# A change to a kernel

A Trainium2 kernel in Tile. Each change is traced through the code before it is run; then its result is given, and at the end why.

## The inputs

From the reference program:

~~~python
kernel_name = 'mk_gps_d4_gnn_r8_0fbc34'
~~~

The reference program's inputs, by name, type and shape:

~~~text
x: float32 [1250, 512]
src: int32 [20000]
dst: int32 [20000]
L0_gnn_W: float32 [512, 512]
L0_gnn_b: float32 [512]
L0_mix_ln1_g: float32 [2, 512]
L0_mix_ln1_b: float32 [2, 512]
L0_mix_ln2_g: float32 [2, 512]
L0_mix_ln2_b: float32 [2, 512]
L0_mix_Wq: float32 [2, 512, 512]
L0_mix_bq: float32 [2, 512]
L0_mix_Wk: float32 [2, 512, 512]
L0_mix_bk: float32 [2, 512]
L0_mix_Wv: float32 [2, 512, 512]
L0_mix_bv: float32 [2, 512]
L0_mix_Wo: float32 [2, 512, 512]
L0_mix_bo: float32 [2, 512]
L0_mix_proj: float32 [2, 256, 64]
L0_mix_W1: float32 [2, 512, 2048]
L0_mix_b1: float32 [2, 2048]
L0_mix_W2: float32 [2, 2048, 512]
L0_mix_b2: float32 [2, 512]
L0_ffn_gate_w: float32 [8, 512]
L0_ffn_w1: float32 [8, 512, 128]
L0_ffn_b1: float32 [8, 128]
L0_ffn_w2: float32 [8, 128, 512]
L0_ffn_b2: float32 [8, 512]
L0_ffn_sw1: float32 [512, 512]
L0_ffn_sb1: float32 [512]
L0_ffn_sw2: float32 [512, 512]
L0_ffn_sb2: float32 [512]
L1_gnn_W_l: float32 [512, 512]
L1_gnn_b_l: float32 [512]
L1_gnn_W_r: float32 [512, 512]
L1_gnn_gamma: float32 [512]
L1_gnn_beta: float32 [512]
L1_mix_norm_w: float32 [1, 1, 512]
L1_mix_w_qkv: float32 [512, 1536]
L1_mix_mem_kv: float32 [2, 8, 64, 8]
L1_mix_w_out: float32 [512, 512]
L1_mix_b_out: float32 [512]
L1_mix_out_norm_w: float32 [1, 1, 512]
L1_ffn_gw1: float32 [512, 256]
L1_ffn_gb1: float32 [256]
L1_ffn_gw2: float32 [256, 8]
L1_ffn_gb2: float32 [8]
L1_ffn_we1: float32 [8, 512, 1024]
L1_ffn_be1: float32 [8, 1024]
L1_ffn_we2: float32 [8, 1024, 512]
L1_ffn_be2: float32 [8, 512]
L2_gnn_W1: float32 [512, 512]
L2_gnn_b1: float32 [512]
L2_gnn_W2: float32 [512, 512]
L2_gnn_b2: float32 [512]
L2_mix_Wqkv: float32 [1536, 512]
L2_mix_Wout: float32 [512, 512]
L2_mix_bout: float32 [512]
L2_ffn_gate_w: float32 [512, 8]
L2_ffn_w1: float32 [8, 512, 256]
L2_ffn_w2: float32 [8, 256, 256]
L2_ffn_w3: float32 [8, 256, 512]
L2_ffn_n1: float32 [8, 256]
L2_ffn_n2: float32 [8, 256]
L3_gnn_W: float32 [512, 512]
L3_gnn_b: float32 [512]
L3_mix_W_v: float32 [512, 512]
L3_mix_W_theta: float32 [512, 512]
L3_ffn_gate_w: float32 [8, 512]
L3_ffn_w1: float32 [8, 512, 256]
L3_ffn_b1: float32 [8, 256]
L3_ffn_w2: float32 [8, 256, 512]
L3_ffn_b2: float32 [8, 512]
~~~

## The kernel

This version passes the check below. Parts that the changes do not touch are left out, as marked.

~~~python
from contextlib import ExitStack
import concourse.bass as bass
import concourse.tile as tile
from concourse import mybir
from concourse._compat import with_exitstack
from concourse.masks import make_identity
F32 = mybir.dt.float32
F16 = mybir.dt.float16
BF16 = mybir.dt.bfloat16
I32 = mybir.dt.int32
AF = mybir.ActivationFunctionType
OP = mybir.AluOpType
AX = mybir.AxisListType
T = 1250
D = 512
P = 128
NT, TP = 10, 125
NC = D // P
CH = [(0, 500), (500, 500), (1000, 250)]
H, C = 8, 64
E = 8
NB = 256
NE = 20000
EC = NE // TP
# ... lines 25 to 44 left out
def gps_d4_kernel(ctx: ExitStack, tc: tile.TileContext, a: dict, out: bass.AP):
# ... lines 46 to 50 left out
    wpool = ctx.enter_context(tc.tile_pool(name="wpool", bufs=3))
    dram = ctx.enter_context(tc.tile_pool(name="dram", bufs=1, space=bass.MemoryType.DRAM))
    psum = ctx.enter_context(tc.tile_pool(name="psum", bufs=8, space=bass.MemoryType.PSUM))
    x = None
    AT = None
# ... lines 56 to 106 left out
    def copy(o, i):
        turn[0] += 1
        if turn[0] % 2:
            nc.vector.tensor_copy(o, i)
        else:
            nc.scalar.copy(o, i)
    def bank():
        return psum.tile([P, 512], F32, tag="ps", name="ps")
    def load_w(src, n=D, engine=None):
# ... lines 116 to 119 left out
    def row_bc(src, n=D):
        r = S.small.tile([P, D], F32, tag="row", name="row")
# ... lines 122 to 127 left out
    def tok(t):
        return slice(t * TP, (t + 1) * TP)
# ... lines 130 to 135 left out
    def transposed(src):
        ps = bank()
        for c in range(NC):
            nc.tensor.transpose(ps[:, tok(c)], src[:, fea(c)], ident[:TP, :TP])
        return ps[:, :NC * TP].rearrange("p (c t) -> p c t", t=TP)
    def ln_stats(src):
        st = S.small.tile([TP, NT, 6], F32, tag="st", name="st")
        mv = S.small.tile([TP, NT, 2], F32, tag="mv", name="mv")
        for t in range(NT):
            nc.vector.bn_stats(st[:, t, :], src[:, t, :])
# ... lines 146 to 148 left out
        nc.vector.reciprocal(rstd, rstd)
        return mv, rstd
    def ln_tile(o, src, mv, rstd, t):
        nc.vector.tensor_scalar(o, src[:, t, :], mv[:, t, 0:1], rstd[:, t:t + 1],
                                op0=OP.subtract, op1=OP.mult)
    def ln_one(o, src, t, between=lambda: None):
        st = S.small.tile([TP, 6], F32, tag="st1", name="st1", bufs=4)
        nc.vector.bn_stats(st, src[:, t, :])
# ... lines 157 to 160 left out
        nc.vector.reciprocal(mv[:, 2:3], mv[:, 2:3])
        nc.vector.tensor_scalar(o, src[:, t, :], mv[:, 0:1], mv[:, 2:3], op0=OP.subtract, op1=OP.mult)
        return mv
    def ln_both(pool):
        xn = nat(pool, "xn")
        xnT = trn(pool, "xnT")
        mv, rstd = ln_stats(x)
        for t in range(NT):
            ln_tile(xn[:, t, :], x, mv, rstd, t)
            copy(xnT[:, :, tok(t)], transposed(xn[:, t, :]))
        return xn, xnT
    def ln_T(pool, src=None, gb=None):
        src = x if src is None else src
        xT = trn(pool, "xnT")
        mv, rstd = ln_stats(src)
        for t in range(NT):
            z = S.small.tile([TP, D], F32, tag="z", name="z")
            ln_tile(z, src, mv, rstd, t)
            ps = transposed(z)
            if gb is None:
                copy(xT[:, :, tok(t)], ps)
# ... lines 182 to 184 left out
    def ln_rows(pool, rows, then):
        xT = trn(pool, "xnT")
        for t in range(NT):
# ... lines 188 to 192 left out
            nc.vector.reciprocal(mv[:, 2:3], mv[:, 2:3])
            z = pool.tile([TP, D], F32, tag="z", name="z", bufs=5)
            nc.vector.tensor_scalar(z, x[:, t, :], mv[:, 0:1], mv[:, 2:3], op0=OP.subtract, op1=OP.mult)
            move(nc.sync, rows[tok(t), :], z)
            nc.scalar.copy(xT[:, :, tok(t)], transposed(z))
            then(xT, t)
        return xT
    def add_row(dst, row, engine=None):
        for t in range(NT):
            (engine or nc.gpsimd).tensor_tensor(dst[:, t, :], dst[:, t, :], row[:TP, :], op=OP.add)
    def add_to(dst, ps):
        nc.vector.tensor_tensor(dst, ps, dst, op=OP.add)
# ... lines 205 to 208 left out
    def top2(sc):
        r = []
        for i in range(2):
# ... lines 212 to 216 left out
            first = S.small.tile([TP, NT], F32, tag="first", name="first")
            nc.vector.tensor_reduce(first, eq, AX.X, OP.max)
            oh = S.small.tile([TP, NT, E], F32, tag=f"oh{i}", name=f"oh{i}")
            nc.vector.tensor_tensor(oh, rev, bc(first, E), op=OP.is_equal)
            r += [m, oh]
            if i == 0:
                rest = S.small.tile([TP, NT, E], F32, tag="rest", name="rest")
                nc.vector.scalar_tensor_tensor(rest, oh, -3e38, sc, op0=OP.mult, op1=OP.add)
                sc = rest
        return r
    def softmax8(lg):
# ... lines 228 to 230 left out
        nc.vector.tensor_tensor(s, lg, bc(m, E), op=OP.subtract)
        nc.scalar.activation(s, s, AF.Exp)
        nc.vector.tensor_reduce(m, s, AX.X, OP.add)
        nc.vector.reciprocal(m, m)
        nc.vector.tensor_tensor(s, s, bc(m, E), op=OP.mult)
        return s
    def choice_weights(m1, m2, soft):
        w1 = S.small.tile([TP, NT], F32, tag="w1", name="w1")
        w2 = S.small.tile([TP, NT], F32, tag="w2", name="w2")
        if soft:
            nc.vector.tensor_tensor(w2, m2, m1, op=OP.subtract)
            nc.scalar.activation(w2, w2, AF.Exp)
            nc.vector.tensor_scalar(w1, w2, 1.0, None, op0=OP.add)
            nc.vector.reciprocal(w1, w1)
            nc.vector.tensor_tensor(w2, w2, w1, op=OP.mult)
        else:
# ... lines 247 to 249 left out
            nc.vector.reciprocal(s, s)
# ... lines 251 to 253 left out
    def place(tmp, n_, m1, oh1, m2, oh2, soft=True, aside=lambda n: None):
# ... lines 255 to 263 left out
        ps = bank()
# ... lines 265 to 269 left out
        aside(3)
# ... lines 271 to 286 left out
        v.tensor_tensor(q[:, 0, :], end[:, 1, :], n[:, 1, :], op=OP.subtract)
        v.tensor_scalar(q[:, 0, :], q[:, 0, :], 2.0 * SL, None, op0=OP.mult)
        v.tensor_scalar(q[:, 1, :], n[:, 1, :], 2.0 * SL, None, op0=OP.mult)
        v.tensor_tensor(q[:, 2, :], end[:, 0, :], n[:, 0, :], op=OP.subtract)
# ... lines 291 to 297 left out
        slot = sm("r_slot", [TP, NT, E])
        v.tensor_tensor(slot, rank[:, :NT, :], q_(0), op=OP.add)
        v.tensor_tensor(slot, slot, single, op=OP.add)
# ... lines 301 to 320 left out
        ps = bank()
# ... lines 322 to 343 left out
        def weights():
            rest = sm("r_rest", [TP, 2, NT])
            v.tensor_copy(rest[:, 0, :], w1)
            v.tensor_copy(rest[:, 1, :], w2)
            piece = sm("r_piece", [TP, 3, 2, NT], BF16)
            for k in range(3):
                v.tensor_copy(piece[:, k], rest)
                if k < 2:
                    v.tensor_tensor(rest, rest, piece[:, k], op=OP.subtract)
# ... lines 353 to 362 left out
    class Experts:
        def __init__(self, pool, rows, idx, exi, weights, rare, ahead=2, bufs=6):
# ... lines 365 to 385 left out
        def start(self):
            for _ in range(self.ahead):
                self.fetch()
        def each(self, first, last):
            for n in range(first, last):
# ... lines 391 to 400 left out
    def by_feature(pool, xg):
        xgT = pool.tile([P, NC, 2 * SL], F32, tag="xgT", name="xgT", bufs=2)
        for j, g in enumerate(xg):
# ... lines 404 to 408 left out
    def put(pool, ps, i, scale, bias=None):
        y = pool.tile([SL, D], F32, tag="y", name="y", bufs=3)
        if bias is None:
            nc.scalar.mul(y, ps, scale)
        else:
            nc.vector.tensor_tensor(y, ps, bias, op=OP.add)
            nc.scalar.mul(y, y, scale)
        nc.scalar.dma_start(yd[i * SL:(i + 1) * SL, :], y)
    yd = dram.tile([NTI * SL, D], F32, name="yd")
    slots = [const.tile([TP, 2 * NT], I32, name=f"slots{n}") for n in range(4)]
    def arrive(pool, n, t, k):
# ... lines 420 to 422 left out
        tc.keep_in_program_order(nc.vector.tensor_tensor(x[:, t, :], x[:, t, :], y, op=OP.add))
    def arrive_normed(n, place, use):
        with tc.tile_pool(name="came", bufs=1) as pool:
# ... lines 426 to 430 left out
    class Gate:
# ... lines 432 to 434 left out
        def tile(self, xT, t):
            at = t % 4
            if at == 0:
                self.ps = bank()
            mm(self.ps[:E, tok(at)], [(self.gw[:, c, :], xT[:, c, tok(t)]) for c in range(self.kc)])
            if at == 3 or t == NT - 1:
                o = (t - at) * TP
                nc.vector.tensor_copy(self.T[:, o:o + (at + 1) * TP], self.ps[:E, :(at + 1) * TP])
        def logits(self):
            ps = bank()
            for t in range(NT):
                nc.tensor.transpose(ps[:TP, t * E:(t + 1) * E], self.T[:, tok(t)], ident[:E, :E])
# ... lines 447 to 449 left out
    def load_gate(src):
        k = src.shape[0] // P
        g = S.small.tile([P, NC, E], F32, tag="gw", name="gw")
        nc.sync.dma_start(g[:, :k, :], src.rearrange("(c p) e -> p c e", p=P))
        return g
    def expert_row(pool, src, e):
        r = pool.tile([P, D], F32, tag="erow", name="erow", bufs=3)
        nc.sync.dma_start(r, src[bass.ds(e, 1), :].to_broadcast([P, D]))
# ... lines 458 to 475 left out
    inv_in = None
    heavy = const.tile([1, 1], I32, name="heavy")
    EG = 10
    NEG = EC // EG
    adj = dram.tile([T * T + P, 1], F32, name="adj")
    class Graph:
        def __init__(self, pool, first, x):
            self.pool = pool
            self.next = 0
            nc.vector.tensor_scalar(first, x[:, 7:, :].rearrange("p t d -> p (t d)")[:, :T], 3e38, 0.0,
                                    op0=OP.is_gt, op1=OP.is_lt)
            for t in range(NT):
                move(nc.gpsimd, adj[t * TP * T:(t + 1) * TP * T, :].rearrange("(p d) o -> p (d o)", d=T), first)
            nc.gpsimd.dma_start(adj[T * T:T * T + TP, :], first[:, 0:1])
            n = RARE * SL // 8
            for k in range(8):
                r = (NTI - RARE) * SL + k * n
                nc.gpsimd.dma_start(yd[r:r + n, :], first[:n, :D])
            self.count = pool.tile([TP, EC], F32, name="count")
            self.cell = pool.tile([TP, EC], I32, name="cell")
        def start(self, z):
            pool = self.pool
            with tc.tile_pool(name="edges", bufs=1) as ep:
                half = EC // 2
                ei = ep.tile([half, 2, 2, TP], I32, name="ei")
                for k, n in enumerate(("src", "dst")):
# ... lines 502 to 505 left out
                self.keys = dram.tile([EC, TP], F32, name="keys")
                nc.sync.dma_start(self.keys.rearrange("(p c) e -> p (c e)", c=2), kf.rearrange("p c e -> p (c e)"))
# ... lines 508 to 517 left out
            nc.vector.tensor_scalar(self.off, self.key, self.waste, None, op0=OP.subtract)
# ... lines 519 to 524 left out
        def add(self):
# ... lines 526 to 530 left out
            row = pool.tile([TP, EG, TP], F32, tag="keyrow", name="keyrow", bufs=2)
            at = slice(g * EG, (g + 1) * EG)
            k = self.keys[at, :]
            row_in = bass.AP(tensor=k.tensor, offset=k.offset, ap=[[0, TP], [1, EG * TP]])
            move(nc.sync, row.rearrange("p j e -> p (j e)"), row_in)
            n = self.count[:, at]
            for j in range(EG):
                same = pool.tile([TP, TP], F32, tag="same", name="same", bufs=2)
                nc.vector.scalar_tensor_tensor(same, row[:, j, :], self.key[:, g * EG + j:g * EG + j + 1], self.mask,
                                               op0=OP.is_equal, op1=OP.mult, accum_out=n[:, j:j + 1])
            m = pool.tile([TP, EG], F32, tag="first", name="first", bufs=2)
# ... lines 542 to 546 left out
        def fetch(self, pool):
            nonlocal AT, inv_in
            ap = ctx.enter_context(tc.tile_pool(name="adjacency", bufs=1, side="right"))
            AT = ap.tile([TP, NT, T], BF16, name="AT")
            inv_in = ap.tile([P, T], F32, name="inv_in")
            self.into = pool.tile([TP, T], F32, name="into")
            for t in range(NT):
                at = pool.tile([TP, T], F32, tag="at", name="at", bufs=2)
                move(nc.gpsimd, at, adj[t * TP * T:(t + 1) * TP * T, :].rearrange("(p d) o -> p (d o)", d=T))
                nc.vector.tensor_copy(AT[:, t, :], at)
# ... lines 557 to 561 left out
        def degrees(self):
# ... lines 563 to 565 left out
            nc.tensor.transpose(ps[:1, :TP], most, ident[:TP, :TP])
            one = S.small.tile([1, 1], F32, tag="one", name="one")
            nc.vector.tensor_reduce(one, ps[:1, :TP], AX.X, OP.max)
            nc.vector.tensor_scalar(heavy, one, 256.0, None, op0=OP.is_gt)
            ps = bank()
            for d in range(NT):
                mm(ps[:TP, d:d + 1], [(self.into[:, tok(d)], ones[:TP, 0:1])])
            nc.vector.tensor_copy(degI, ps[:TP, :NT])
            for c0, cn in CH:
                ps = bank()
                mm(ps[:, :cn], [(ones[:TP, :], self.into[:, c0:c0 + cn])])
                nc.vector.tensor_scalar(inv_in[:, c0:c0 + cn], ps[:, :cn], 1.0, None, op0=OP.max)
            nc.vector.reciprocal(inv_in, inv_in)
    def inv_sqrt_deg(deg):
        r = S.small.tile([TP, NT], F32, tag="dis", name="dis")
# ... lines 581 to 589 stand in the diff
    def gather(d, rows):
        ps = bank()
        mm(ps[:TP, :], [(AT[:, s, tok(d)], rows[:, s, k, :]) for s in range(NT) for k in range(3)])
        return ps[:TP, :]
    def gather_T(f, c0, cn, rows):
        ps = bank()
        mm(ps[:, :cn], [(rows[:, s, k, fea(f)], AT[:, s, c0:c0 + cn]) for s in range(NT) for k in range(3)])
        return ps[:, :cn]
    def over(rows, by_node, use):
        some = nc.values_load(heavy[0:1, 0:1], min_val=0, max_val=1)
        with tc.If(some > 0):
            with tc.tile_pool(name="over", bufs=1) as pool:
                for c0, cn in CH:
                    ds = tiles_of(c0, cn)
                    ps = [bank() for _ in range(len(ds) if by_node else NC)]
                    for s in range(NT):
                        at = pool.tile([TP, 500], F32, tag="at", name="at", bufs=2)
                        nc.sync.dma_start(at[:, :cn], adj[s * TP * T:(s + 1) * TP * T, :]
                                          .rearrange("(p d) o -> p (d o)", d=T)[:, c0:c0 + cn])
                        lo = pool.tile([TP, 500], BF16, tag="lo", name="lo", bufs=2)
                        nc.vector.tensor_tensor(lo[:, :cn], at[:, :cn], AT[:, s, c0:c0 + cn], op=OP.subtract)
                        for k in range(3):
                            flags = dict(start=(s == 0 and k == 0), stop=(s == NT - 1 and k == 2))
                            if by_node:
                                for (_, o), b in zip(ds, ps):
                                    nc.tensor.matmul(b[:TP, :], lo[:, o:o + TP], rows[:, s, k, :], **flags)
                            else:
                                for f, b in enumerate(ps):
                                    nc.tensor.matmul(b[:, :cn], rows[:, s, k, fea(f)], lo[:, :cn], **flags)
                    if by_node:
                        for (d, _), b in zip(ds, ps):
                            use(d, b[:TP, :])
                    else:
                        for f, b in enumerate(ps):
                            use(f, c0, cn, b[:, :cn])
    soon = {}
    def gained(xT, t, ps, gb):
        g, b, k = gb
        for c in range(NC):
            if c % 2:
                nc.scalar.activation(xT[:, c, tok(t)], ps[:, c, :], AF.Identity, bias=col(b, k + c), scale=col(g, k + c))
            else:
                nc.vector.tensor_scalar(xT[:, c, tok(t)], ps[:, c, :], col(g, k + c), col(b, k + c),
                                        op0=OP.mult, op1=OP.add)
    def l0_front(pool, x0, xn, hs):
# ... lines 635 to 638 left out
        before = None
        for t in range(NT + 1):
            if t < NT:
                mv = ln_one(xn[:, t, :], x0, t)
# ... lines 643 to 645 left out
                nc.vector.reciprocal(r[:, 1:2], r[:, 1:2])
                z = S.small.tile([TP, D], F32, tag="z", name="z")
                nc.vector.tensor_scalar(z, xn[:, t, :], r[:, 1:2], None, op0=OP.mult)
                xnT = S.small.tile([P, NC, TP], F32, tag="xnTt", name="xnTt")
                nc.scalar.copy(xnT, transposed(xn[:, t, :]))
                gained(yT, t, transposed(z), ("L0_mix_ln1_g", "L0_mix_ln1_b", 0))
                nc.gpsimd.tensor_tensor(xn[:, t, :], xn[:, t, :], bo[:TP, :], op=OP.add)
            if before is not None:
                u, m = before
                ps = bank()
                mm(ps[:TP, :], [(m[:, c, :], w[:, c, :]) for c in range(NC)])
                nc.vector.tensor_tensor(hs[:, u, :], ps[:TP, :], b[:TP, :], op=OP.add)
            before = t, xnT
        return yT, z
# ... lines 660 to 671 stand in the diff
            nc.vector.tensor_tensor(x[:, t, :], x[:, t, :], u, op=OP.add)
            nc.gpsimd.tensor_tensor(x[:, t, :], x[:, t, :], xn[:, t, :], op=OP.add)
    NORM = 64.0 ** -0.25
    RATIO = 256.0 ** -0.5
    def l0_attention(pool, i, xm, yT=None, aside=lambda: None):
        if yT is None:
            yT = ln_T(pool, xm, ("L0_mix_ln1_g", "L0_mix_ln1_b", 4 * i))
            add_row(xm, row_bc(a["L0_mix_bo"][i]), nc.vector)
        pj = S.small.tile([P, NB], F32, tag="pj", name="pj", bufs=1)
        nc.sync.dma_start(pj[0:C, :], a["L0_mix_proj"][i])
        nc.sync.dma_start(pj[C:P, :], a["L0_mix_proj"][i])
        cx = pool.tile([P, H, 2, C + 1], F32, tag="cx", name="cx")
        def proj_T(w, c, c0, cn, o, b):
            ps = bank()
            mm(ps[:, :cn], [(w[:, k, fea(c)], yT[:, k, c0:c0 + cn]) for k in range(NC)])
            nc.vector.tensor_scalar(o, ps[:, :cn], col(b, 4 * i + c), NORM, op0=OP.add, op1=OP.mult)
        with tc.tile_pool(name=f"kv{i}", bufs=1) as kp:
            v = kp.tile([TP, NT, H, C + 1], F32, tag="v", name="v")
# ... lines 690 to 692 left out
            wk = load_w(a["L0_mix_Wk"][i])
            tiny = S.small.tile([P, P], F32, tag="tiny", name="tiny", bufs=1)
            nc.vector.memset(tiny, 1e-4 * RATIO)
            floor = kp.tile([P, H, C + 1], F32, tag="floor", name="floor")
            def values():
                for t in range(NT):
                    ps = bank()
                    mm(ps[:TP, :], [(yT[:, c, tok(t)], wv[:, c, :]) for c in range(NC)])
# ... lines 701 to 706 left out
            def keys(c):
                kT = kp.tile([P, T], F32, tag="kT", name="kT", bufs=2)
                for c0, cn in CH:
                    proj_T(wk, c, c0, cn, kT[:, c0:c0 + cn], "L0_mix_bk")
                half = S.small.tile([TP, NT, 2], F32, tag="half", name="half")
                ps = bank()
                for c0, cn in CH:
                    sq = kp.tile([P, 500], F32, tag="sq", name="sq", bufs=2)
                    nc.scalar.activation(sq[:, :cn], kT[:, c0:c0 + cn], AF.Square)
                    for t, o in tiles_of(c0, cn):
                        mm(ps[:TP, 2 * t:2 * t + 2], [(sq[:, o:o + TP], halves)])
                nc.vector.tensor_copy(half, ps[:TP, :2 * NT].rearrange("p (t h) -> p t h", h=2))
                return kT, half
            def dashes(kT, low, t0):
                ex = kp.tile([TP, 2, 2, NB], F32, tag="ex", name="ex", bufs=7)
                ps = [bank() for _ in range(2)]
                for u in range(2):
                    for j in range(2):
                        hp = slice(j * C, (j + 1) * C)
                        mm(ps[j][:TP, u * NB:(u + 1) * NB], [(kT[hp, tok(t0 + u)], pj[hp, :])])
# ... lines 727 to 733 left out
            def weighted(c, low, half):
# ... lines 735 to 748 left out
                for j in range(2):
                    nc.scalar.activation(f[:, j, :], f[:, j, :], AF.Exp, bias=ng[:, j:j + 1], scale=-1.0)
                    w = kp.tile([TP, NT, C + 1], F32, tag=f"vw{j}", name=f"vw{j}", bufs=2)
# ... lines 752 to 754 left out
            class Context:
                def __init__(self, c, vw, ex):
                    self.c, self.vw, self.ex = c, vw, ex
                    self.ps = [bank() for _ in range(2)]
# ... lines 759 to 764 left out
                def end(self):
                    for j in range(2):
                        ct = kp.tile([C + 1, NB], F32, tag="ct", name="ct", bufs=2)
                        nc.scalar.copy(ct, self.ps[j][:C + 1, :NB])
# ... lines 769 to 777 left out
            aside()
            kT, half = keys(0)
            for c in range(NC):
# ... lines 781 to 788 left out
                aside()
# ... lines 790 to 792 left out
                if c + 1 < NC:
                    kT, half = keys(c + 1)
# ... lines 795 to 798 left out
        with tc.tile_pool(name=f"q{i}", bufs=1) as qp:
            wq = load_w(a["L0_mix_Wq"][i])
            wo = load_w(a["L0_mix_Wo"][i])
# ... lines 802 to 823 left out
            def mixed(t, qf):
                qfT = qp.tile([P, H, 2, TP], F32, tag="qfT", name="qfT", bufs=2)
                for h in range(0, H, 2):
                    ps = bank()
                    for k in range(4):
                        nc.tensor.transpose(ps[:, tok(k)], qf[:, h + k // 2, (k % 2) * P:(k % 2 + 1) * P],
# ... lines 830 to 834 left out
                for g in range(2):
# ... lines 836 to 841 left out
                    nc.vector.reciprocal(rd[:, 4 * g:4 * g + 4], pv[:, :, C])
# ... lines 843 to 845 left out
                copy(oT, transposed(ov.rearrange("p h c -> p (h c)")))
                ps = bank()
                mm(ps[:TP, :], [(oT[:, c, :], wo[:, c, :]) for c in range(NC)])
                add_to(xm[:, t, :], ps[:TP, :])
            before = None
            for c0, cn in CH:
# ... lines 852 to 856 left out
                for t, o in tiles_of(c0, cn):
# ... lines 858 to 860 left out
                    aside()
                    before = t, qf
            mixed(*before)
    def l0_mlp(pool, i, xm):
        yT = ln_T(pool, xm, ("L0_mix_ln2_g", "L0_mix_ln2_b", 4 * i))
        add_row(xm, row_bc(a["L0_mix_b2"][i]), nc.vector)
        with tc.tile_pool(name=f"mlp{i}", bufs=1) as mp:
# ... lines 868 to 872 left out
    def layer0_mixers():
# ... lines 874 to 876 left out
        with tc.tile_pool(name="l0a", bufs=1) as pool:
            xn = nat(pool, "xn")
            hs = nat(pool, "hs")
            with tc.tile_pool(name="l0n", bufs=1) as lp:
# ... lines 881 to 884 left out
                yT, z = l0_front(pool, x0, xn, hs)
                graph.start(z)
            for i in range(2):
                if i == 0:
                    l0_attention(pool, i, xn, yT, graph.add)
                else:
                    l0_attention(pool, i, xn)
                if i == 0:
                    while graph.next < NEG:
                        graph.add()
                    l0_mlp(pool, i, xn)
                else:
                    gscope.close()
                    x = ctx.enter_context(tc.tile_pool(name="rows", bufs=1, side="right")).tile([TP, NT, D], F32, name="x")
                    with tc.tile_pool(name="fetch", bufs=1) as fp:
                        graph.fetch(fp)
                        load_x(nc.gpsimd, x)
                        l0_mlp(pool, i, xn)
                        graph.degrees()
            with tc.tile_pool(name="gnn", bufs=1) as gp:
                l0_gnn(gp, hs, xn)
# ... lines 906 to 915 left out
    def layer0_ffn():
        DF = 128
        rows = dram.tile([T, D], F32, name="rows0")
        with tc.tile_pool(name="l0o", bufs=1) as op:
            def weights(e, n):
                w1 = op.tile([P, NC, DF], F32, tag="w1", name="w1", bufs=4)
                nc.sync.dma_start(w1, a["L0_ffn_w1"][bass.ds(e, 1), :, :].rearrange("o (c p) f -> p (o c) f", p=P))
                b1 = op.tile([P, 1], F32, tag="b1", name="b1", bufs=4)
                nc.sync.dma_start(b1, a["cols"][:, bass.ds(e + COL["L0_ffn_b1"], 1)])
                w2 = op.tile([P, D], F32, tag="w2", name="w2", bufs=4)
                nc.sync.dma_start(w2, a["L0_ffn_w2"][bass.ds(e, 1), :, :].rearrange("o f h -> f (o h)"))
# ... lines 927 to 930 left out
            def shared():
                hs = {}
                def hidden(c0, cn):
                    hs[c0] = op.tile([P, NC, 500], F32, tag="shT", name="shT", bufs=2)
                    for f in range(NC):
                        ps = bank()
                        mm(ps[:, :cn], [(sw1[:, c, fea(f)], xT[:, c, c0:c0 + cn]) for c in range(NC)])
                        nc.scalar.activation(hs[c0][:, f, :cn], ps[:, :cn], AF.Relu, bias=col("L0_ffn_sb1", f))
                        yield
                def output(c0, cn):
                    for t, o in tiles_of(c0, cn):
                        ps = bank()
                        mm(ps[:TP, :], [(hs[c0][:, k, o:o + TP], sw2[:, k, :]) for k in range(NC)])
# ... lines 944 to 948 left out
            def pieces(n):
                for _ in range(n):
                    next(shared, None)
            shared = shared()
            with tc.tile_pool(name="l0b", bufs=1) as pool:
                gate = Gate(pool, load_gate(a["L0_ffn_gate_w"]))
                for t in range(NT + 1):
                    if t < NT:
                        z = pool.tile([TP, D], F32, tag="z", name="z", bufs=5)
                        ln_one(z, x, t)
                        move(nc.sync, rows[tok(t), :], z)
                        nc.scalar.copy(xT[:, :, tok(t)], transposed(z))
# ... lines 961 to 964 left out
                idx, exi, slot_weights = place(pool, 3, m1, oh1, m2, oh2, soft=False, aside=pieces)
# ... lines 966 to 970 left out
            with tc.tile_pool(name="l0e", bufs=1) as pool:
                def use(_, loads):
                    for tiles, (w1, b1, w2, b2), xg in loads:
# ... lines 974 to 980 left out
                        for j, t in enumerate(tiles):
# ... lines 982 to 989 left out
    class LinearAttention:
# ... lines 991 to 993 left out
        def q_start(self, pool, t, wq):
            ps = bank()
            mm(ps[:TP, :], [(self.xT[:, c, tok(t)], wq[:, c, :]) for c in range(NC)])
# ... lines 997 to 1000 left out
            nc.vector.tensor_tensor(q, pv, bc(m, C), op=OP.subtract)
# ... lines 1002 to 1006 left out
            nc.vector.reciprocal(m, m)
            nc.vector.tensor_tensor(q, q, bc(m, C), op=OP.mult)
            return q
        def q_end(self, pool, q):
            qT = pool.tile([P, NC, TP], F32, tag="qT", name="qT", bufs=3)
            nc.scalar.copy(qT, transposed(q.rearrange("p h c -> p (h c)")))
# ... lines 1013 to 1022 left out
        def v_tile(self, v, t, wv):
            ps = bank()
            mm(ps[:TP, :], [(self.xT[:, c, tok(t)], wv[:, c, :]) for c in range(NC)])
            if self.rs is None:
                nc.scalar.copy(v[:, t, :], ps[:TP, :])
            else:
                nc.scalar.mul(v[:, t, :], ps[:TP, :], self.rs[:, t:t + 1])
        def v_mem(self):
# ... lines 1031 to 1036 left out
            nc.scalar.copy(self.mv, ps[:NMEM, :])
        def k_start(self, kp, c, wk, row):
            nk = T if self.mem is None else T + NMEM
            kT = kp.tile([P, T + NMEM], F32, tag="kT", name="kT", bufs=2)
            for c0, cn in CH:
                ps = bank()
                mm(ps[:, :cn], [(wk[:, k, fea(c)], self.xT[:, k, c0:c0 + cn]) for k in range(NC)])
                if row is None:
                    nc.scalar.copy(kT[:, c0:c0 + cn], ps[:, :cn])
                else:
                    nc.vector.tensor_tensor(kT[:, c0:c0 + cn], ps[:, :cn], row[:, c0:c0 + cn], op=OP.mult)
# ... lines 1048 to 1052 left out
            nc.vector.reciprocal(m[:, 1:2], m[:, 1:2])
# ... lines 1054 to 1056 left out
        def k_end(self, kp, c, kT, m, v, wo):
            kn = kp.tile([TP, NT, P], F32, tag="kn", name="kn", bufs=1)
            for t0 in range(0, NT, 4):
                k = min(4, NT - t0)
                ps = bank()
                for j in range(k):
                    nc.tensor.transpose(ps[:TP, fea(j)], kT[:, tok(t0 + j)], ident)
                copy(kn[:, t0:t0 + k, :], ps[:TP, :k * P].rearrange("p (t d) -> p t d", d=P))
            pairs = [(v[:, t, fea(c)], kn[:, t, :]) for t in range(NT)]
            if self.mem is not None:
# ... lines 1067 to 1069 left out
                copy(km, ps[:NMEM, :P])
                pairs.append((self.mv[:, fea(c)], km))
            ps = bank()
            mm(ps[:, :P], pairs)
            cb = S.small.tile([P, P], F32, tag="cb", name="cb")
            nc.vector.memset(cb, 0.0)
            for j in range(2):
                b = slice(j * C, (j + 1) * C)
                nc.vector.tensor_copy(cb[b, b], ps[b, b])
            ps = bank()
            mm(ps, [(cb, wo[:, c, :])])
            nc.scalar.mul(self.mix[:, c, :], ps, m[:, 1:2])
        def keys(self, kp, wk, row, v, wo):
            last = None
            for c in range(NC):
                k = self.k_start(kp, c, wk, row)
                if c:
                    self.k_end(kp, c - 1, *last, v, wo)
                last = k
            self.k_end(kp, NC - 1, *last, v, wo)
    def layer1_mixers():
        scales = dram.tile([T, 1], F32, name="scales")
        with tc.tile_pool(name="l1x", bufs=1) as pool:
            xn = nat(pool, "n1")
            xnT = trn(pool, "xnT")
            wv, wk, wo = soon["L1"]
            rs = S.small.tile([TP, NT], F32, tag="rs", name="rs", bufs=1)
            att = LinearAttention(pool, xnT, 64.0 ** -0.5, rs, a["L1_mix_mem_kv"])
            v = nat(pool, "n2")
            def turn(t, _, mv):
                n = S.small.tile([TP, 1], F32, tag="norm", name="norm", bufs=3)
                nc.scalar.activation(n, mv[:, 1:2], AF.Sqrt, scale=float(D))
                nc.vector.tensor_scalar(n, n, mv[:, 2:3], 1e-12, op0=OP.mult, op1=OP.max)
                nc.vector.reciprocal(rs[:, t:t + 1], n)
                nc.scalar.copy(xnT[:, :, tok(t)], transposed(xn[:, t, :]))
                if t:
                    att.v_tile(v, t - 1, wv)
            arrive_normed(3, lambda _, t: xn[:, t, :], turn)
            att.v_tile(v, NT - 1, wv)
            for t in range(NT):
                tc.keep_in_program_order(nc.gpsimd.tensor_tensor(x[:, t, :], x[:, t, :], xn[:, t, :], op=OP.add))
            nc.sync.dma_start(scales.rearrange("(t p) o -> p (t o)", p=TP), rs)
            wr = load_w(a["L1_gnn_W_r"])
            att.v_mem()
            rows = pool.tile([TP, NT, 3, D], BF16, name="n3")
            for t in range(NT):
                thirds(pool, xn[:, t, :], rows[:, t])
            with tc.tile_pool(name="l1k", bufs=1) as kp:
                row = kp.tile([P, T], F32, name="row")
                nc.sync.dma_start(row, bass.AP(tensor=scales.tensor, offset=scales.offset, ap=[[0, P], [1, T]]))
                att.keys(kp, wk, row, v, wo)
            wl = load_w(a["L1_gnn_W_l"])
            wq = normed_w(0, norm_gain())
            mT = pool.tile([P, NC, T], F32, tag="n2", name="mT")
            for f in range(NC):
                for c0, cn in CH:
                    nc.vector.tensor_tensor(mT[:, f, c0:c0 + cn], gather_T(f, c0, cn, rows), inv_in[:, c0:c0 + cn], op=OP.mult)
            def more(f, c0, cn, ps):
                nc.vector.tensor_tensor(ps, ps, inv_in[:, c0:c0 + cn], op=OP.mult)
                add_to(mT[:, f, c0:c0 + cn], ps)
            over(rows, False, more)
            hT = pool.tile([P, NC, T], F32, tag="n1", name="hT")
            for f in range(NC):
# ... lines 1133 to 1144 left out
                nc.vector.reciprocal(g[:, 0:1], g[:, 0:1])
                nc.vector.tensor_tensor(g[:, 0:1], g[:, 0:1], col("L1_gnn_gamma", f), op=OP.mult)
                nc.vector.tensor_tensor(g[:, 1:2], mv[:, 0:1], g[:, 0:1], op=OP.mult)
                nc.vector.tensor_tensor(g[:, 1:2], col("L1_gnn_beta", f), g[:, 1:2], op=OP.subtract)
# ... lines 1149 to 1152 left out
            def turned_back(t):
                ps = bank()
                for c in range(NC):
                    nc.tensor.transpose(ps[:TP, fea(c)], hT[:, c, tok(t)], ident)
                add_to(x[:, t, :], ps[:TP, :])
            def use(t, rows):
# ... lines 1159 to 1165 left out
                nc.vector.reciprocal(n, n)
# ... lines 1167 to 1169 left out
            with tc.tile_pool(name="l1o", bufs=1) as op:
                att.out(op, wq, use)
    def layer1_ffn():
        KH = 8
        rows = dram.tile([T, D], F32, name="rows1")
        with tc.tile_pool(name="l1o", bufs=1) as op:
            c0 = COL["L1_ffn_be1"]
            late = []
            def weights(e, n):
                pools = [wpool] * 3 + [op] if n % 2 == 0 and n < experts.often else [late[0]] * 4
                w = [p.tile([P, NC, D], F32, tag="w", name="w", bufs={wpool: 3, op: 1}.get(p, 4)) for p in pools]
                for u in range(2):
                    nc.sync.dma_start(w[u], a["L1_ffn_we1"][bass.ds(e, 1), :, u * D:(u + 1) * D]
                                      .rearrange("o (c p) h -> p (o c) h", p=P))
                b1 = op.tile([P, KH], F32, tag="b1", name="b1", bufs=3)
                nc.sync.dma_start(b1, a["cols"][:, bass.ds(e * KH + c0, KH)])
                for u in range(2):
                    nc.sync.dma_start(w[2 + u], a["L1_ffn_we2"][bass.ds(e, 1), u * D:(u + 1) * D, :]
                                      .rearrange("o (k p) d -> p (o k) d", p=P))
                return w[0:2], b1, w[2:4], expert_row(op, a["L1_ffn_be2"], e)
            with tc.tile_pool(name="l1b", bufs=1) as pool:
# ... lines 1191 to 1194 left out
                def then(xT, t):
                    for q0, cn in CH:
# ... lines 1197 to 1202 left out
                        for t, _ in tiles_of(q0, cn):
# ... lines 1204 to 1212 left out
            with tc.tile_pool(name="l1e", bufs=1) as pool:
                late.append(pool)
                def use(_, loads):
                    for tiles, (w1, b1, w2, b2), xg in loads:
# ... lines 1217 to 1223 left out
                        for j, t in enumerate(tiles):
# ... lines 1225 to 1230 left out
    def layer2_mixers():
        with tc.tile_pool(name="l2x", bufs=1) as pool:
            xn = nat(pool, "n1")
            xnT = trn(pool, "xnT")
            wv, wk, wo = soon["L2"]
            att = LinearAttention(pool, xnT, 1.0)
            v = nat(pool, "n2")
            def turn(t, *_):
                nc.scalar.copy(xnT[:, :, tok(t)], transposed(xn[:, t, :]))
                if t:
                    att.v_tile(v, t - 1, wv)
            arrive_normed(0, lambda _, t: xn[:, t, :], turn)
            att.v_tile(v, NT - 1, wv)
            row = S.small.tile([P, D], F32, tag="bias", name="bias", bufs=1)
            r1, r2 = row_bc(a["L2_mix_bout"]), row_bc(a["L2_gnn_b2"])
            nc.gpsimd.tensor_tensor(row, r1, r2, op=OP.add)
            rows = pool.tile([TP, NT, 3, D], BF16, name="n3")
            for t in range(NT):
                thirds(pool, xn[:, t, :], rows[:, t])
            wq = load_w(a["L2_mix_Wqkv"][:, :D])
            w1, w2 = load_w(a["L2_gnn_W1"]), load_w(a["L2_gnn_W2"])
            with tc.tile_pool(name="l2k", bufs=1) as kp:
                att.keys(kp, wk, None, v, wo)
            with tc.tile_pool(name="l2o", bufs=1) as op:
                def use(t, rows):
                    add_to(x[:, t, :], rows)
                    nc.gpsimd.tensor_tensor(x[:, t, :], x[:, t, :], row[:TP, :], op=OP.add)
                att.out(op, wq, use)
            sT = pool.tile([P, NC, T], F32, tag="n2", name="sT")
            for f in range(NC):
                for c0, cn in CH:
                    nc.vector.tensor_tensor(sT[:, f, c0:c0 + cn], gather_T(f, c0, cn, rows), xnT[:, f, c0:c0 + cn], op=OP.add)
            over(rows, False, lambda f, c0, cn, ps: add_to(sT[:, f, c0:c0 + cn], ps))
            with tc.tile_pool(name="l2g", bufs=1) as gp:
                ffn_unit(gp, sT, w1, w2, AF.Relu, lambda f: col("L2_gnn_b1", f), plain_finish(x))
    def rsqrt(pool, v, tag):
# ... lines 1267 to 1271 left out
        for _ in range(3):
# ... lines 1273 to 1277 left out
    def layer2_ffn():
        DH = 256
        GT = 9
        rows = dram.tile([T, D], F32, name="rows2")
        with tc.tile_pool(name="l2o", bufs=1) as op:
            def cols_of(e, name, tag):
                n = op.tile([P, 2], F32, tag=tag, name=tag, bufs=4)
                nc.sync.dma_start(n, a["cols"][:, bass.ds(e * 2 + COL[name], 2)])
# ... lines 1286 to 1295 left out
            def weights1(e, n):
                w1 = half1().rearrange("p (c n) -> p c n", c=NC)
                nc.sync.dma_start(w1, a["L2_ffn_w1"][bass.ds(e, 1), :, :].rearrange("o (c p) h -> p (o c) h", p=P))
                return w1
            with tc.tile_pool(name="l2b", bufs=1) as pool:
# ... lines 1301 to 1307 left out
            with tc.tile_pool(name="l2e", bufs=1) as pool:
# ... lines 1309 to 1320 left out
                class Group:
# ... lines 1322 to 1327 left out
                    def first(self, source):
# ... lines 1329 to 1331 left out
                        for _ in self.loads:
# ... lines 1333 to 1345 left out
                    def second(self):
# ... lines 1347 to 1349 left out
                        for i, (o, tiles) in zip(self.loads, self.at):
# ... lines 1351 to 1353 left out
                            nc.sync.dma_start(w2, a["L2_ffn_w2"][bass.ds(e, 1), :, :].rearrange("o (c p) h -> p (o c) h", p=P))
# ... lines 1355 to 1368 left out
                    def third(self):
                        for i, (o, tiles) in zip(self.loads, self.at):
# ... lines 1371 to 1373 left out
                            nc.sync.dma_start(w3, a["L2_ffn_w3"][bass.ds(e, 1), :, :].rearrange("o (c p) h -> p (o c) h", p=P))
# ... lines 1375 to 1380 left out
                            for j, t in enumerate(tiles):
# ... lines 1382 to 1384 left out
                def use(loads, source):
                    n = -(-len(loads) // 3)
                    g = [Group([experts.loads[k][0] for k in loads[i * n:(i + 1) * n]]) for i in range(3)]
                    g[0].first(source)
                    g[1].first(source)
                    g[0].second()
                    g[2].first(source)
# ... lines 1392 to 1397 left out
    def layer3_mixers():
        with tc.tile_pool(name="l3a", bufs=1) as pool:
            xnT, hs = trn(pool, "xnT"), nat(pool, "hs")
            dis = inv_sqrt_deg(degI)
            rows = pool.tile([TP, NT, 3, D], BF16, name="hs3")
            sums = [bank() for _ in range(NC)]
            w = []
            def product(t):
                ps = bank()
                mm(ps[:TP, :], [(xnT[:, c, tok(t)], w[0][:, c, :]) for c in range(NC)])
                nc.scalar.mul(hs[:, t, :], ps[:TP, :], dis[:, t:t + 1])
                thirds(pool, hs[:, t, :], rows[:, t])
            def turn(t, xn, _):
                if t == 0:
                    w.append(load_w(a["L3_gnn_W"], engine=nc.gpsimd))
                nc.scalar.copy(xnT[:, :, tok(t)], transposed(xn))
                for c in range(NC):
                    nc.tensor.matmul(sums[c][:, c * P:], xn[:, fea(c)], xn[:, c * P:],
# ... lines 1416 to 1418 left out
            arrive_normed(1, lambda pool, _: pool.tile([TP, D], F32, tag="xn", name="xn", bufs=3), turn)
# ... lines 1420 to 1424 left out
            for c in range(NC):
                copy(gram[:, c, c * P:], sums[c][:, c * P:])
            for c in range(1, NC):
# ... lines 1428 to 1430 left out
                copy(gram[:, c, :c * P], ps[:, :c * P])
            over(rows, True, lambda d, ps: add_to(hs[:, d, :], ps))
            def graph(t):
                ps = gather(t, rows)
                u = S.small.tile([TP, D], F32, tag="u", name="u")
                nc.vector.tensor_tensor(u, ps, hs[:, t, :], op=OP.add)
                nc.vector.scalar_tensor_tensor(u, u, dis[:, t:t + 1], b[:TP, :], op0=OP.mult, op1=OP.add)
# ... lines 1438 to 1442 left out
            for c in range(NC):
                ps = bank()
                mm(ps, [(gram[:, k, fea(c)], wv[:, k, :]) for k in range(NC)])
                copy(half[:, c, :], ps)
# ... lines 1447 to 1452 left out
            mean = S.small.tile([P, D], F32, tag="row", name="row")
            nc.scalar.copy(mean[:TP, :], ps[:TP, :])
            add_row(x, mean)
            graph(1)
            for c in range(NC):
                ps = bank()
                mm(ps, [(wt[:, k, fea(c)], half[:, k, :]) for k in range(NC)])
                nc.scalar.mul(kv[:, c, :], ps, 1.0 / (T * D ** 0.5))
            for t in range(NT):
# ... lines 1462 to 1464 left out
                mm(ps[:TP, :], [(xnT[:, c, tok(t)], kv[:, c, :]) for c in range(NC)])
                add_to(x[:, t, :], ps[:TP, :])
    def layer3_ffn():
        DF = 256
        rows = dram.tile([T, D], F32, name="rows3")
        with tc.tile_pool(name="l3o", bufs=1) as op:
            def weights(e, n):
# ... lines 1472 to 1475 left out
                nc.sync.dma_start(w1, a["L3_ffn_w1"][bass.ds(e, 1), :, :].rearrange("o (c p) f -> p (o c) f", p=P))
                nc.sync.dma_start(b1, a["cols"][:, bass.ds(e * 2 + COL["L3_ffn_b1"], 2)])
                nc.sync.dma_start(w2, a["L3_ffn_w2"][bass.ds(e, 1), :, :].rearrange("o (k p) d -> p (o k) d", p=P))
                return w1, b1, w2, expert_row(op, a["L3_ffn_b2"], e)
            with tc.tile_pool(name="l3b", bufs=1) as pool:
# ... lines 1481 to 1487 left out
            with tc.tile_pool(name="l3e", bufs=1) as pool:
                def use(_, loads):
                    for tiles, (w1, b1, w2, b2), xg in loads:
# ... lines 1491 to 1497 left out
                        for j, t in enumerate(tiles):
# ... lines 1499 to 1502 left out
            with tc.tile_pool(name="take", bufs=1) as pool:
                for t in range(NT):
                    for k in range(2):
                        arrive(pool, 2, t, k)
                    move(nc.sync, out[tok(t), :], x[:, t, :])
    for stage in (layer0_mixers, layer0_ffn, layer1_mixers, layer1_ffn,
                  layer2_mixers, layer2_ffn, layer3_mixers, layer3_ffn):
        with tc.tile_pool(name="small", bufs=2) as S.small:
# ... lines 1511 to 1513 left out
def _layout(inputs):
    import numpy as np
    given = {k: np.asarray(v) for k, v in inputs.items()}
    packed = {n for n, _ in COLS}
    arrays = {k: np.ascontiguousarray(v.T if k in _TURNED else v) for k, v in given.items() if k not in packed}
    arrays["L0_mix_proj"] = np.ascontiguousarray(given["L0_mix_proj"].transpose(0, 2, 1))
    arrays["cols"] = np.ascontiguousarray(
        np.concatenate([given[n].reshape(-1, P) for n, _ in COLS], axis=0).T)
# ... lines 1522 to 1538 left out
~~~

## The check

Each version is built for the chip and then run in the instruction-level simulator with its race detector on. The run must end, and the outputs must be finite and agree with the reference within bounds. A version can fail by a data race, a semaphore race, a deadlock, NaN or inf, wrong values, a read of memory that it has not written, or a refusal by the build. The simulator fills memory that was never written with NaN and refuses most reads of bytes that still belong to an earlier tile. Tile gives a tile its slot at its first write; tiles of one tag take their slots in the order in which the code first writes them, while other ready work may be reordered; a deadlock over slots is found when the kernel is built.

## Change 1, to the kernel above

~~~diff
--- before.py
+++ after.py
@@ -581,9 +581,9 @@
         nc.scalar.activation(r, deg, AF.Sqrt, bias=ones[:TP, 0:1])
         nc.vector.reciprocal(r, r)
         return r
-    def thirds(pool, src, o):
+    def thirds(pool, src, o, bufs=1):
         nc.scalar.copy(o[:, 0, :], src)
-        rest = pool.tile([TP, D], F32, tag="rest3", name="rest3")
+        rest = pool.tile([TP, D], F32, tag="rest3", name="rest3", bufs=bufs)
         nc.vector.tensor_tensor(rest, src, o[:, 0, :], op=OP.subtract)
         nc.scalar.copy(o[:, 1, :], rest)
         nc.vector.tensor_tensor(o[:, 2, :], rest, o[:, 1, :], op=OP.subtract)
@@ -660,12 +660,17 @@
     def l0_gnn(pool, hs, xn):
         dis = inv_sqrt_deg(degO)
         rows = pool.tile([TP, NT, 3, D], BF16, name="hs3")
-        for t in range(NT):
-            nc.scalar.mul(hs[:, t, :], hs[:, t, :], dis[:, t:t + 1])
-            thirds(pool, hs[:, t, :], rows[:, t])
+        first = [bank() for _ in range(3)]
+        for s in range(NT):
+            nc.scalar.mul(hs[:, s, :], hs[:, s, :], dis[:, s:s + 1])
+            thirds(pool, hs[:, s, :], rows[:, s], 3)
+            for d, ps in enumerate(first):
+                for k in range(3):
+                    nc.tensor.matmul(ps[:TP, :], AT[:, s, tok(d)], rows[:, s, k, :],
+                                     start=(s == 0 and k == 0), stop=(s == NT - 1 and k == 2))
         over(rows, True, lambda d, ps: add_to(hs[:, d, :], ps))
         for t in range(NT):
-            ps = gather(t, rows)
+            ps = first[t][:TP, :] if t < 3 else gather(t, rows)
             u = S.small.tile([TP, D], F32, tag="u", name="u")
             nc.vector.tensor_tensor(u, ps, hs[:, t, :], op=OP.add)
             nc.scalar.activation(u, u, AF.Relu, scale=dis[:, t:t + 1])
~~~

### Trace

1. The diff, in order.
- `thirds` gains `bufs=1`, and its `rest3` tile, [125, 512] F32 or 2048 bytes per partition, is now created with `bufs=bufs`.
- `l0_gnn` takes three PSUM tiles with `first = [bank() for _ in range(3)]`, tag `ps`, pool of 8.
- The loop over `s` scales `hs`, calls `thirds` with 3 buffers, then issues 9 matmuls into the three banks.
- After `over`, `ps` is `first[t][:TP, :]` for t = 0, 1, 2 and `gather(t, rows)` for t = 3 to 9.

2. `thirds` at its other callers. Layers 1, 2 and 3 call `thirds(pool, ..., rows[:, t])` with pools `l1x`, `l2x` and `l3a`, each opened with `bufs=1`. The explicit default of 1 equals the pool's own count, so `rest3` there keeps one slot. In the `gnn` pool every call passes 3, so no tag carries two counts. This place closes.

3. Rotation of `rest3` in `l0_gnn`. Trip s=0 writes slot 0, s=1 slot 1, s=2 slot 2, and s=3 wants a slot whose readers are done. The readers are `nc.scalar.copy(o[:, 1, :], rest)` and the Vector subtract that writes `o[:, 2, :]`. Both belong to the same call, and neither needs anything from a later trip. At s=9 the tenth tile reuses a slot released by trip 6 or later. No cycle can form.

4. Space. `gnn` grows by two slots, 4096 bytes. With the shown tiles there are `x` 20480, `AT` 10·1250·2 = 25000, `inv_in` 5000, `hs3` 30720, `rest3` 6144, `over` 2·2000 + 2·1000 = 6000, and in `l0a` `xn` and `hs` 20480 each, `xnT` 20000, `cx` 4160: 158464 bytes. Layer 1 while `l1k` is open holds `x`, `AT`, `inv_in` (50480), `n1`, `xnT`, `n2`, `n3` (91680), `rest3` 2048, and in `l1k` `row` 5000, two `kT` of at least 5000 and `kn` 5120, which is at least 164328. The constants and `small` are left out, so a full total cannot be formed. The printed peak of a later stage exceeds the new one by over 5 KiB, and nothing printed shows an overflow.

5. Operands of the new matmuls. Stationary is `AT[:, s, tok(d)]`, BF16 [125, 125]; moving is `rows[:, s, k, :]`, BF16 [125, 512]; the output is [125, 512] F32, 2048 bytes per partition. The Trainium skill's PSUM page limits one matmul output to one 2 KiB bank, so the width fits exactly. All operands start at partition 0.

6. Accumulation flags. For d=0 the start is true only at s=0, k=0; s=0, k=1 adds; s=5 adds three times; s=9, k=2 stops. That makes 30 matmuls per bank, 90 in all. Three groups are open together. Would one group's start clear another's bits? The skill's PSUM page says a first matmul clears bits over its own 2 KiB bank and the quadrants written. Each `bank()` is a [128, 512] F32 tile, a full bank, so the three groups lie in three banks and none touches another's bits.

7. Equality with the removed computation. `gather(d, rows)` multiplies `AT[:, s, tok(d)]` with `rows[:, s, k, :]` over s and, inside it, k. The new loop visits (s, k) in the same order for each d. `first[0]`, `first[1]`, `first[2]` therefore hold what `gather(0)` to `gather(2)` gave.

8. Who writes `rows` before the first read? At s=0 the call `thirds(pool, hs[:, 0, :], rows[:, 0], 3)` writes all three pieces, k = 0 and 1 on ScalarE and k = 2 on VectorE. The three k matmuls follow in the code, so Tile records the dependencies. Later trips write other `rows[:, s]` slices. `AT` was filled in `graph.fetch`, before `l0_gnn`, and no printed line after it writes `AT`. `over` only reads it.

9. Does moving the product before `over` change the sum? `over` adds its corrections into `hs[:, d, :]`, and the product reads `rows`, made from `hs` before that. After `over`, `u = ps + hs[:, t, :]` takes both parts in either version. The scaling `hs[:, s, :] *= dis` is still done for all ten tiles before `over`.

10. Banks during `over`. Three banks are held from s=0 until the three adds after the conditional, leaving five. With `by_node` true, chunk (0, 500) needs 4 banks, (500, 500) needs 4, (1000, 250) needs 2. Chunk 0 brings the held count to 7. Chunk 1 takes the eighth and then three that chunk 0 frees through `use(d, b[:TP, :])`, a Vector add inside the same block. Chunk 2 takes two more after further adds. Could chunk 1 need a slot of `first`, whose readers come only after the block? That would need fixed rotation of slots. Slots come from a free pool, and `sums = [bank() for _ in range(NC)]` in layer 3 stays held while ten trips of `transposed` and `product` go through the other banks, which fixed rotation could not serve. No wait inside the block points at a reader outside it.

11. Banks after `over`. t=0 frees the first held bank once its Vector add has read it; t=1 and t=2 do likewise. t=3 calls `gather`, which has five other banks available as the block's tiles are released. Nothing in `gather` must finish before the reads of `first`, so the order of first writes is consistent.

12. Collisions. The Vector read of `first[t]` follows the last TensorE write of that bank by a tracked dependency, and matmuls of `gather(3)` go to a different live tile, hence another bank. The skill's PSUM page puts the hazard within one bank and quadrant, which separate banks avoid. If the branch is not taken, no instruction in it touches `first`, so the values survive.

13. Weighing. No fault came out of the places examined. The riskiest new access is the Vector read of `first[0..2]` after a conditional that claims four banks of its own; it closes because 3 + 4 = 7 of the 8 slots and because each chunk's `use` frees its banks inside the block. The remaining doubt is space in lines not printed. The forecast is that the version passes.

Verdict before the run: it passes the check (chance of passing: 90 in 100).

### Result

The version deadlocked.

~~~text
DeadlockException: Deadlock detected!
Tile w_8934 (needed by I-8935, InstDMACopy from kernel.py::118) is waiting for a slot of tag 'w' (without tag= or offset=, a tile's tag is its name) of pool 'wpool' (bufs=3); all of that tag's slots are held by w_7598, w_7600, w_8928.
Tile ps_6877 (needed by I-6873, BassTileConditionalBlock from kernel.py::600) is waiting for a slot of tag 'ps' (without tag= or offset=, a tile's tag is its name) of pool 'psum' (bufs=8); only 3 of that tag's slots are held (by ps_6706, ps_6707, ps_6708), but this control-flow block can't start until as many are free as its body uses.
If the tiles on a line above must be live at the same time, raise bufs= for their tag or give some of them another tag.
  line 1541, in kernel: nc = build(arrays)
  line 1535, in build: with tile.TileContext(nc) as tc:
~~~

## Trying a fix

The second line of the message concerns tag `ps`: `psum` has 8 slots, `ps_6706` to `ps_6708` hold 3, and the conditional block I-6873 starts only when as many are free as its body uses. The three held tiles fit `first`. In `over` with `by_node` true the chunks take 4, 4 and 2 banks, ten tiles; five free slots did not suffice. The reads of `first` stand after `over`, so the block waits for banks whose readers wait for the block. Step 10 let banks recycle inside a block that had already started. The `w` line, tag of `wpool`, is likely only a consequence. The repair must read all three banks before `over`; adding them to `hs` needs no new tile. Layer 3 already copies `sums` out first.

~~~diff
--- before.py
+++ after.py
@@ -669,10 +669,14 @@
                     nc.tensor.matmul(ps[:TP, :], AT[:, s, tok(d)], rows[:, s, k, :],
                                      start=(s == 0 and k == 0), stop=(s == NT - 1 and k == 2))
+        for d, ps in enumerate(first):
+            add_to(hs[:, d, :], ps[:TP, :])
         over(rows, True, lambda d, ps: add_to(hs[:, d, :], ps))
         for t in range(NT):
-            ps = first[t][:TP, :] if t < 3 else gather(t, rows)
             u = S.small.tile([TP, D], F32, tag="u", name="u")
-            nc.vector.tensor_tensor(u, ps, hs[:, t, :], op=OP.add)
-            nc.scalar.activation(u, u, AF.Relu, scale=dis[:, t:t + 1])
+            if t < 3:
+                nc.scalar.activation(u, hs[:, t, :], AF.Relu, scale=dis[:, t:t + 1])
+            else:
+                nc.vector.tensor_tensor(u, gather(t, rows), hs[:, t, :], op=OP.add)
+                nc.scalar.activation(u, u, AF.Relu, scale=dis[:, t:t + 1])
             nc.vector.tensor_tensor(x[:, t, :], x[:, t, :], u, op=OP.add)
             nc.gpsimd.tensor_tensor(x[:, t, :], x[:, t, :], xn[:, t, :], op=OP.add)
~~~

The three Vector adds release every bank of `first` before the block, which then finds the eight slots it could have before the change. `rows` was made from the scaled `hs`, and each add waits for those reads, so the products are unchanged. Each sum for t below 3 keeps its terms; only a taken branch changes their rounding order. The two extra `rest3` slots, 4096 bytes, remain the main doubt. Chance of passing: 91 in 100.

The patched version passed the check.

The run confirms that emptying `first` into `hs` before `over` ends the deadlock; the `w` line went with it, as guessed. The patched version was not run on a chip. The patch cures the fault for the check and keeps the early products, giving up only the banks held across the block. "must read all three banks before `over`" is too strong: a smaller demand by the block would also fit. Nothing printed shows whether the run took the branch of `over` in layer 0, so the sums of a taken branch rest on the argument of the try.

## Why change 1 failed

A Tile `If` is scheduled as one discrete unit, and by the message it enters only when the slots that its body uses are free together. Banks that chunks free inside it therefore cannot count as free at its start. Before the change no bank was held across the block in layer 0, because every `gather` came after `over`. The block asks for more than five slots, since five were free, and for at most eight, since the patched version passes with a pool of eight. The exact number is not printed, and it is not the ten tiles of all chunks.

On a chip. The build stops while the instructions are being ordered, so no program exists and nothing reaches a chip.

The trace in hindsight. Step 10 went wrong. It let chunk 1 take "the eighth and then three that chunk 0 frees through `use(d, b[:TP, :])`", and asked only whether a wait inside the block points at a reader outside. The wait is at the block's entry. The rule that everything inside an `If` is scheduled as one discrete unit, together with `bank()` called inside the chunk loop, should have raised that question. The demand at entry was never counted.

The layer 3 comparison in step 10 speaks for a free pool but not for a block: `sums` is emptied into `gram` before `over` is called, so it never spans one.

Step 13 repeats the error as "3 + 4 = 7 of the 8 slots", taking one chunk's need for the whole body's. Step 11 starts behind a block that can never start: the reads of `first`, as the change placed them, add `hs`, which the block may write, so they cannot begin until the block ends. The byte sums in step 4 recount correctly.

To carry over. When a change holds tiles across a Tile `If`, their readers come after it and its body takes tiles of the same tag, compare the slots that the whole body uses with those that stay free at its entry. That number can be larger than one trip's need and, where the tiles of all trips together outnumber the pool's slots, smaller than those tiles.
